# A change to a kernel

A Trainium2 kernel in raw Bass for eight cores. Each change is traced through the code before it is run; then its result is given, and at the end why.

## The inputs

From the reference program:

~~~python
kernel_name = 'mk_prb_d1_jaxref_1024_1d85bb'
def setup_inputs(seed: int = 0):
    np.random.seed(seed)
    _w = jnp.asarray
    def _L0_attn_setup():
        import jax, jax.numpy as jnp
        import numpy as np
        B, T, DM, H, D = (2, 4096, 1024, 16, 64)
        HD = H * D
        PHASE_SCALE = 10.0
        def _multiscale_phasors(num_heads, head_dim):
            d = np.arange(head_dim, dtype=np.float32) / head_dim
            base = 10000.0 ** (-d)
            head_scale = 2.0 ** (-np.arange(num_heads, dtype=np.float32))
            return jnp.asarray(2.0 * np.pi * head_scale[:, None] * base[None, :], dtype=jnp.float32)
        def _holo_fused_step(v, binder, probe):
            mem = jnp.cumsum(v * binder, axis=1)
            t = v.shape[1]
            scale = jnp.sqrt(jnp.arange(1, t + 1, dtype=jnp.float32))[None, :, None, None]
            return jnp.real(mem * probe) / scale
        key = jax.random.key(seed)
        k0, k1, k2, k3 = jax.random.split(key, 4)
        x = jax.random.normal(k0, (B, T, DM), jnp.float32)
        Wk = jax.random.normal(k1, (DM, HD), jnp.float32) / np.float32(np.sqrt(DM))
        Wv = jax.random.normal(k2, (DM, HD), jnp.float32) / np.float32(np.sqrt(DM))
        Wo = jax.random.normal(k3, (HD, DM), jnp.float32) / np.float32(np.sqrt(HD))
        gate = jnp.full((H, 2), 0.5, jnp.float32)
        freqs = _multiscale_phasors(H, D)
        return {'x': x, 'Wk': Wk, 'Wv': Wv, 'Wo': Wo, 'gate': gate, 'freqs': freqs}
    _L0_attn_in = _L0_attn_setup()
    def _L0_ffn_setup():
        import jax, jax.numpy as jnp
        import numpy as np
        NUM_EXPERTS = 8
        N_EMBD = 1024
        D_FF = 4 * N_EMBD
        B, S = (4, 2048)
        key = jax.random.key(seed)
        ks = jax.random.split(key, 6)
        x = jax.random.normal(ks[0], (B, S, N_EMBD), dtype=jnp.float32)
        gate_w = jax.random.normal(ks[1], (N_EMBD, NUM_EXPERTS), dtype=jnp.float32) * 0.02
        w1 = jax.random.normal(ks[2], (NUM_EXPERTS, N_EMBD, D_FF), dtype=jnp.float32) * 0.02
        b1 = jnp.zeros((NUM_EXPERTS, D_FF), dtype=jnp.float32)
        w2 = jax.random.normal(ks[3], (NUM_EXPERTS, D_FF, N_EMBD), dtype=jnp.float32) * 0.02
        b2 = jnp.zeros((NUM_EXPERTS, N_EMBD), dtype=jnp.float32)
        return {'x': x, 'gate_w': gate_w, 'w1': w1, 'b1': b1, 'w2': w2, 'b2': b2}
    _L0_ffn_in = _L0_ffn_setup()
    _d = {
        "L0_attn_x": _L0_attn_in["x"],
        "L0_attn_Wk": _L0_attn_in["Wk"],
        "L0_attn_Wv": _L0_attn_in["Wv"],
        "L0_attn_Wo": _L0_attn_in["Wo"],
        "L0_attn_gate": _L0_attn_in["gate"],
        "L0_attn_freqs": _L0_attn_in["freqs"],
        "L0_ffn_gate_w": _L0_ffn_in["gate_w"],
        "L0_ffn_w1": _L0_ffn_in["w1"],
        "L0_ffn_b1": _L0_ffn_in["b1"],
        "L0_ffn_w2": _L0_ffn_in["w2"],
        "L0_ffn_b2": _L0_ffn_in["b2"],
    }
    _x0 = _d["L0_attn_x"]
    _d["L0_attn_x"] = jax.random.normal(jax.random.fold_in(jax.random.key(seed), 1), (4, 4096, 1024), dtype=_x0.dtype)
    del _x0
    return _d
~~~

## The kernel

This version passes the check below. Parts that the changes do not touch are left out, as marked.

~~~python
import contextlib
import numpy as np
import ml_dtypes
import concourse.bass as bass
import concourse.mybir as mybir
from concourse.bass_utils import run_bass_kernel_spmd
F32 = mybir.dt.float32
BF16 = mybir.dt.bfloat16
I32 = mybir.dt.int32
AF = mybir.ActivationFunctionType
ALU = mybir.AluOpType
AX = mybir.AxisListType
P = 128
KT = 8
DM = KT * P
NCT = 32
DFF = NCT * P
NE = 8
NLT = 16
TOWN = NLT * P
# ... lines 21 to 31 stand in the diff
C2 = 0.0019353071795864769
PI_LO = 3.1415925025939941
PI_HALF = 1.5707963267948966
PSC = 10.0 * INV_2PI
TURN = 6.283184
class Line:
    def __init__(self, sem):
        self.sem, self.n, self.q = sem, 0, []
    def op(self, fn, *toks):
        self.n += 1
        self.q.append((toks, fn, self.sem, 1))
        return (self.sem, self.n)
    def quiet(self, fn, *toks):
        self.q.append((toks, fn, None, 0))
    def dma(self, slot, fn, *toks):
        slot.n += 16
        self.q.append((toks, fn, slot.sem, 16))
        return (slot.sem, slot.n)
    def run(self, eng):
        seen = {}
        for toks, fn, sem, step in self.q:
            for tok in toks:
                if tok is not None and seen.get(id(tok[0]), 0) < tok[1]:
                    seen[id(tok[0])] = tok[1]
                    eng.wait_ge(tok[0], tok[1])
# ... lines 57 to 59 left out
class Slot:
    def __init__(self, sem):
        self.sem, self.n = sem, 0
    def tok(self):
        return (self.sem, self.n)
def build_program():
    nc = bass.Bass("TRN2", target_bir_lowering=False)
    ein = lambda nm, shp, dt=F32: nc.dram_tensor(nm, shp, dt, kind="ExternalInput")
    xown = ein("xown", [TOWN, DM])
    xfh = ein("xfh", [TOWN, DM])
    wk = ein("wk", [DM, DM])
    wv = ein("wv", [DM, DM])
    wo = ein("wo", [DM, DM])
    w1 = ein("w1", [NE, DM, DFF])
    w2 = ein("w2", [NE, DFF, DM])
    cf_d = ein("cf", [P, 640])
    cb_d = ein("cb", [P, 384], BF16)
    tau_d = ein("tau", [1, LR])
# ... lines 78 to 85 stand in the diff
        size = cols * (4 if dt in (F32, I32) else 2)
        if off is None:
            off = at[0]
            at[0] += (size + 31) // 32 * 32
        return nc.alloc_sbuf_tensor_at(nm, [P, cols], dt, offset=off), off
    wks, final_off = sb("wks", KT * DM, BF16)
    wvs, _ = sb("wvs", KT * DM, BF16)
    rot, _ = sb("rot", KT * 2 * LR)
    cs = []
    cs_off = at[0]
    for k in range(NCS):
# ... lines 97 to 113 stand in the diff
    xsr, xsr_off = sb("xsr", 3 * DM, BF16)
    yr = xsr
    xnb = [sb("xnb%d" % k, DM, BF16, xsr_off + 2048 * k)[0] for k in range(3)]
# ... lines 117 to 127 stand in the diff
    cf, _ = sb("cfs", 640)
    cb, _ = sb("cbs", 384, BF16)
    gws = cf[:, 576:640]
    tau, tau_off = sb("tau_s", LR)
    one, _ = sb("one", 8)
    st, _ = sb("st", 2 * 12)
    mv, _ = sb("mv", 2 * 4)
    al, _ = sb("al", KT * 8)
    cpos, _ = sb("cpos", KT * 2)
    cas, _ = sb("cas", KT * 2)
    bnd, _ = sb("bnd", KT * 2)
    m2, _ = sb("m2", 4)
    m4, _ = sb("m4", 2)
# ... lines 141 to 144 left out
    ohp, _ = sb("ohp", NLT * 2 * NE, BF16)
    rd4, _ = sb("rd4", 64)
    wtok, _ = sb("wtok", NLT)
    wall, _ = sb("wall", NLT)
    pall, _ = sb("pall", NLT)
    ball, _ = sb("ball", NLT)
    base, _ = sb("base", 1)
# ... lines 152 to 162 stand in the diff
    onesb = cb[:, 256:384]
    ps = lambda nm: es.enter_context(nc.psum_tensor(nm, [P, CH], F32))
    yb = [ps("yb%d" % k) for k in range(4)]
    wb = [ps("wb%d" % k) for k in range(4)]
    bank_free = [()] * 4
    bank_at = [0]
    def bank():
        k = bank_at[0] % 4
        bank_at[0] += 1
        return k, wb[k], bank_free[k]
    sem = lambda nm: es.enter_context(nc.semaphore(nm))
    T, V, S = Line(sem("t")), Line(sem("v")), Line(sem("s"))
    Y, G = Line(sem("y")), Line(sem("g"))
    slot = lambda nm: Slot(sem("d_" + nm))
    d_set = slot("set")
    d_xt = [slot("xt%d" % k) for k in range(4)]
    d_xr = [slot("xr%d" % k) for k in range(3)]
# ... lines 180 to 190 stand in the diff
    t_set = Y.dma(d_set, lambda e: e.dma_start(cb[:], cb_d[:, :]))
    t_set = Y.dma(d_set, lambda e: e.dma_start(
        tau[:], ap(tau_d, 0, [[0, P], [1, LR]])))
    for k, val in enumerate((MAGIC, PI_HALF, 0.0, 1e-5)):
        V.op(lambda e, k=k, val=val: e.memset(one[:, k:k + 1], val))
    V.op(lambda e: e.memset(cpos[:], 0.0))
    V.op(lambda e: e.memset(cas[:], 0.0))
    V.op(lambda e: e.memset(bnd[:], 0.0))
# ... lines 199 to 206 stand in the diff
    rv3 = lambda half: ap(rot, half * LR, [[KT * 2 * LR, P], [2 * LR, KT], [1, LR]])
    t_r = [None]
    def rotor(j):
        q = slice(j * LR, (j + 1) * LR)
        r = rot[:, (2 * j + 1) * LR:(2 * j + 2) * LR]
        t = V.op(lambda e: e.tensor_scalar(
            pth[:, q], tau[:], cf[:, FC + j:FC + j + 1], None, ALU.mult), t_set)
        t = V.op(lambda e: e.tensor_scalar(
            pn[:, q], pth[:, q], INV_2PI, MAGIC, ALU.mult, ALU.add), t)
        t = V.op(lambda e: e.tensor_scalar(pn[:, q], pn[:, q], MAGIC, None, ALU.subtract), t)
# ... lines 217 to 226 left out
    t_a = V.op(lambda e: e.tensor_scalar(col(2), col(2), PI_LO, -PI_LO, ALU.min, ALU.max), t)
# ... lines 228 to 230 left out
        t2 = S.op(lambda e: e.activation(col(3), col(2), AF.Abs), t_a)
# ... lines 232 to 241 left out
    w3 = lambda t_: ap(t_, 0, [[KT * DM, P], [DM, KT], [1, DM]])
    wsrc = lambda t_: ap(t_, 0, [[DM, P], [DM * P, KT], [1, DM]])
    pieces = []
    for e_ in range(NE):
# ... lines 246 to 252 left out
    ring_tok = {}
# ... lines 254 to 261 left out
        ring_tok[n] = G.dma(d_ring[k], lambda e: e.dma_start(
            ap(ring[k], 0, [[8 * CH, P], [b, a], [1, b]]), src), *toks)
    x_at = [0]
    xt_free = [None] * 4
    st_free = [None] * 2
    nf_free = [()] * 2
    fx_free = [None] * 2
# ... lines 269 to 292 left out
        xt_free[s4] = V.op(lambda e: e.tensor_scalar(
            dst[:], xt[s4][:], mv[:, m:m + 1], mv[:, m + 2:m + 3],
            ALU.subtract, ALU.mult), t, *free)
        return xt_free[s4]
    xr_free = [None] * 3
    lg_t, tr_t = {}, {}
    def rows_own(i, t_nf):
        k3 = i % 3
# ... lines 301 to 305 left out
    def turn_own(i, t_nf):
        s2 = i % 2
        got = []
        for h in range(2):
            kb, b, free = bank()
            for a in range(4):
                kt = 4 * h + a
                f = lambda e, a=a, kt=kt, b=b: e.transpose(
                    b[:, a * P:(a + 1) * P], xnf[s2][:, kt * P:(kt + 1) * P], ident)
                if a < 3:
                    T.quiet(f, t_nf, t_set, *free)
                else:
                    t_tr = T.op(f)
            got.append((kb, b, t_tr))
        return got
# ... lines 321 to 345 stand in the diff
        t = V.op(lambda e: e.tensor_scalar(q(1), pall[:, cols], first, 0.0,
# ... lines 347 to 358 stand in the diff
        for a in range(3):
            t_m = T.op(lambda e, a=a: e.matmul(
                acc[a][0:RT, 0:2 * NE], poh[i][:, a * RT:(a + 1) * RT],
                ohp[:, i * 2 * NE:(i + 1) * 2 * NE], start=(i == 0), stop=(i == NLT - 1)), t)
        return t_m
    def take_lists(t_m):
        h = lambda a: idh[0:RT, a * NE:(a + 1) * NE]
        for a in range(3):
# ... lines 367 to 374 stand in the diff
        W = n * NE
        t8 = lambda t_: ap(t_, 0, [[12 * NE, P], [NE, n], [1, NE]])
        by_e = lambda t_: ap(t_, 0, [[12 * NE, P], [1, n], [n, NE]])
        fix = lambda c: ap(cf, c, [[640, P], [0, n], [1, NE]])
        b, _ = lgp(i0)
        lg = ap(b, 0, [[CH, P], [NE, n], [1, NE]])
        cols = slice(i0, i0 + n)
        t = V.op(lambda e: e.reduce_max(rd4[:, 0:n], lg, axis=AX.X), lg_t[i0 + n - 1])
        t_d = V.op(lambda e: e.tensor_tensor(t8(ra), lg, row8(rd4, 0, n), ALU.subtract), t)
        t_e = S.op(lambda e: e.activation(rc[:, 0:W], ra[:, 0:W], AF.Exp), t_d)
# ... lines 385 to 387 left out
        t_m = V.op(lambda e: e.memset(ap(rm, 0, [[12 * NE, P], [n, NE]]), 0.0), t_ini, t_inc[0])
        t_o = V.op(lambda e: e.tensor_tensor(
            by_e(ohb), t8(rb), row8(rd4, 16, n), ALU.is_equal), t, t_m)
        t_i = V.op(lambda e: e.tensor_tensor_scan(
            inc[:, 0:W], rm[:, 0:W], ohb[:, 0:W], 0.0, ALU.mult, ALU.add), t_o)
        kb, b3, free = bank()
# ... lines 394 to 405 left out
        bank_free[kb] = (t,)
        t = V.op(lambda e: e.reduce_sum(pall[:, cols], by_e(ra), axis=AX.X), t)
        for i in range(i0, i0 + n):
            t_m = lines_up(i, pall[:, i:i + 1], t, t_io[0])
        if i0 + n == NLT:
            take_lists(t_m)
        else:
            m = NLT - n
            t_inc[0] = V.op(lambda e: e.tensor_copy(
                ap(car, 0, [[12 * NE, P], [m, NE], [1, m]]),
                ap(inc, n - 1, [[12 * NE, P], [n, NE], [0, m]])), t_i)
        t = V.op(lambda e: e.tensor_tensor(t8(rb), ap(ohb, 0, [[12 * NE, P], [1, n], [n, NE]]),
                                           fix(EC), ALU.mult), t)
# ... lines 419 to 425 stand in the diff
            T.quiet(lambda e: e.matmul(b4[:, 0:NE], onesb, last(car, n), start=True, stop=False),
                    *free)
            t_p = T.op(lambda e: e.matmul(b4[:, 0:NE], onesb, last(inc, n),
# ... lines 429 to 434 stand in the diff
    chunk_buf = lambda ci: (stg if ci in (1, 3) else xT)
    buf_free = {0: (), 1: ()}
    x_ready = {}
    def fh_norm(*fs):
        for f in fs:
            k, t_x = loaded.pop(0)
            fh_k[f] = (k, stats(k, t_x))
        for f in fs:
            fh_k[f] = (fh_k[f][0], rstd(*fh_k[f]))
        for f in fs:
            k, t = fh_k[f]
            nf_t[f] = norm(k, fxn[f % 2], t, fx_free[f % 2])
            pull()
    fh_k, nf_t = {}, {}
    def turn_rows(f):
        s2, ci, tt = f % 2, f // 4, f % 4
        kb, b, free = bank()
        bb = b[:].bitcast(BF16)
        for kt in range(KT):
            fn = lambda e, kt=kt: e.transpose(
                bb[:, kt * P:(kt + 1) * P], fxn[s2][:, kt * P:(kt + 1) * P], identb)
            if kt < KT - 1:
                T.quiet(fn, nf_t[f], t_set, *free)
            else:
                t_tr = T.op(fn)
        fx_free[s2] = t_tr
        dst = ap(chunk_buf(ci), tt * P, [[KT * CH, P], [CH, KT], [1, P]])
        t_e = S.op(lambda e: e.activation(
            dst, bb.rearrange("p (k t) -> p k t", k=KT), AF.Identity),
            t_tr, *buf_free[ci % 2 if ci < 4 else 0])
        bank_free[kb] = (t_e,)
        x_ready[ci] = (t_e,)
    def load_rows(i):
        f = NLT + i
        nf_t[f] = Y.dma(d_rw[f % 2], lambda e: e.dma_start(
            fxn[f % 2][:], xr_d[i * P:(i + 1) * P, :]), fx_free[f % 2],
            *[d.tok() for d in d_xr])
    def own_turn(i):
        turn_rows(NLT + i)
        if i + 2 < NLT:
# ... lines 475 to 481 stand in the diff
        src = chunk_buf(ci)
        toks = []
        banks = []
        for w_ in (wks, wvs):
            kb, b, free = bank()
            for kt in range(KT):
                fn = lambda e, kt=kt, w_=w_, b=b: e.matmul(
                    b[:], w_[:, kt * DM + j * P:kt * DM + (j + 1) * P],
                    src[:, kt * CH:(kt + 1) * CH], start=(kt == 0), stop=(kt == KT - 1))
                if kt < KT - 1:
# ... lines 492 to 498 left out
        free = body_t.get(s - NCS)
# ... lines 500 to 502 left out
        bank_free[k0] = (t_u,)
        v_t[s] = S.op(lambda e: e.activation(vb[sl][:], b1[:], AF.Identity), toks[1])
        bank_free[k1] = (v_t[s],)
# ... lines 506 to 519 left out
        t2 = V.op(lambda e: e.tensor_scalar(m2[:, 3:4], re, nsa(j), None, ALU.mult))
# ... lines 521 to 526 left out
        first = ap(cs[sl], 0, [[2 * CW, P], [CW, 2]])
# ... lines 528 to 556 left out
        body_t[s] = t_e
# ... lines 558 to 562 left out
    def outs(s):
        c, j, sl = s // 8 - 4, s % 8, s % NCS
        t = edge(s)
        W = 4 * CH
# ... lines 567 to 580 left out
        t_b = V.op(lambda e: e.tensor_tensor(a3, v3, bind, ALU.mult), t)
# ... lines 582 to 589 left out
        t_a = scan(3 * CH, CH, cas[:, 2 * j + 1:2 * j + 2], t_b)
        t = rotate(j, pp[:, CH + LR - 1:CH + LR], pp[:, 2 * CH - 1:2 * CH], t0)
        last = ap(pp, 3 * CH - 1, [[W, P], [CH, 2]])
        carry_t[0] = V.op(lambda e: e.tensor_copy(cas[:, 2 * j:2 * j + 2], last), t_a)
        t1 = V.op(lambda e: e.scalar_tensor_tensor(
            p3, p3, cf[:, GP + j:GP + j + 1], r3, ALU.mult, ALU.mult), t)
        t2 = V.op(lambda e: e.scalar_tensor_tensor(
            a3, a3, cf[:, GA + j:GA + j + 1], probe, ALU.mult, ALU.mult), carry_t[0])
        body_t[s] = t2
        q2 = lambda off: ap(pp, off, [[W, P], [CH, 2], [1, LR]])
        t1 = V.op(lambda e: e.tensor_tensor(q2(0), q2(0), q2(LR), ALU.add), t1)
# ... lines 601 to 608 stand in the diff
    def unit(s):
        if s >= 1:
            sins(s - 1)
        t_u = kv(s) if s < 64 else None
        parts = body(s - 1) if s >= 1 else iter((0, 0))
        next(parts)
        if s < 64:
# ... lines 616 to 646 stand in the diff
    def load_xs(e_):
        for a in range(3):
            xs_t[e_] = G.dma(d_xs, lambda e, a=a: e.indirect_dma_start(
                out=xsr[0:RT, a * DM:(a + 1) * DM], out_offset=None, in_=xr_d[:, :],
                in_offset=bass.IndirectOffsetOnAxis(
                    ap=idx[0:RT, a * NE + e_:a * NE + e_ + 1], axis=0)),
                t_idx[0], *[d.tok() for d in d_xr], *xsr_free[0])
    xsT_t = {}
    def turn_xs(e_):
        for k0 in range(0, KT, 3):
            ks = range(k0, min(KT, k0 + 3))
            kb, b, free = bank()
            bb = b[:].bitcast(BF16)
            for kt in ks:
                for a in range(3):
                    fn = lambda e, kt=kt, a=a, bb=bb, k0=k0: e.transpose(
                        bb[:, (kt - k0) * CAP + a * RT:(kt - k0) * CAP + (a + 1) * RT],
                        xsr[0:RT, a * DM + kt * P:a * DM + (kt + 1) * P], cb[0:RT, 0:RT])
                    if kt == ks[-1] and a == 2:
                        t_m = T.op(fn)
                    else:
                        T.quiet(fn, xs_t[e_], *free)
            m = len(ks)
            t_s = S.op(lambda e, k0=k0, m=m, bb=bb: e.activation(
                xsT[:, k0 * CAP:(k0 + m) * CAP], bb[:, 0:m * CAP], AF.Identity),
                t_m, xsT_free[0])
            bank_free[kb] = (t_s,)
        xsr_free[0] = (t_m,)
        xsT_t[e_] = t_s
    hT_free = [None]
    h_t = {}
    yb_free = [None] * 4
    yT_t = {}
    yr_t = {}
# ... lines 681 to 709 left out
    def y_rows(e_, h):
        for a in range(3):
            kb, b, free = bank()
            bb = b[:].bitcast(BF16)
            for d in range(4):
                fn = lambda e, d=d, a=a, bb=bb: e.transpose(
                    bb[0:RT, d * P:(d + 1) * P],
                    yT[:, (4 * h + d) * CAP + a * RT:(4 * h + d) * CAP + (a + 1) * RT], identb)
                if d < 3:
                    T.quiet(fn, yT_t[h], *free)
                else:
                    t_m = T.op(fn)
            t_s = S.op(lambda e, bb=bb, a=a: e.activation(
                yr[0:RT, a * DM + h * CH:a * DM + (h + 1) * CH], bb[0:RT, 0:CH], AF.Identity),
                t_m, *xsr_free[0])
            bank_free[kb] = (t_s,)
# ... lines 726 to 734 stand in the diff
        for h in range(2):
            for kc in range(NCT):
                n = e_ * 16 + 8 + h * 4 + kc // 8
                k = n % NRING
                for d in range(4):
                    fn = lambda e, d=d, kc=kc, k=k: e.matmul(
                        yb[d][:, 0:CAP],
                        ring[k][:, (kc % 8) * CH + d * P:(kc % 8) * CH + (d + 1) * P],
                        hT[:, kc * CAP:(kc + 1) * CAP], start=(kc == 0), stop=(kc == NCT - 1))
                    if kc == NCT - 1 or (d == 3 and kc % 8 == 7):
                        t_m = T.op(fn, ring_tok[n], h_t[kc])
                        if kc == NCT - 1:
                            yd_t[d] = t_m
                    else:
                        T.quiet(fn, ring_tok[n], h_t[kc], yb_free[d] if kc == 0 else None)
                if kc % 8 == 7:
                    feed(t_m)
                if kc == NCT - 1:
                    for d in range(4):
                        m = 4 * h + d
                        yT_t[h] = S.op(lambda e, d=d, m=m: e.activation(
                            yT[:, m * CAP:(m + 1) * CAP], yb[d][:, 0:CAP], AF.Identity,
                            bias=cf[:, B2 + e_ * KT + m:B2 + e_ * KT + m + 1]),
                            yd_t[d], yTr_t.get(h))
                        yb_free[d] = yT_t[h]
                for fn in at_kc.get(h * NCT + kc, ()):
# ... lines 761 to 785 stand in the diff
    st_t = {}
    def begin(n):
        if n < NLT:
            k, t_x = loaded.pop(0)
            st_t[n] = (k, stats(k, t_x))
    def end(n):
        if n < NLT:
# ... lines 793 to 799 stand in the diff
        pull()
        begin(i + 1)
        got = turn_own(i, t_nf)
# ... lines 803 to 902 stand in the diff
            load_xs(e_)
            turn_xs(e_)
# ... lines 905 to 917 stand in the diff
                T.run(e)
            @block.vector
            def _(e):
                V.run(e)
            @block.scalar
            def _(e):
                S.run(e)
# ... lines 925 to 935 stand in the diff
        for x in lines + all_slots:
            if x.n:
                nc.gpsimd.sem_inc(x.sem, -x.n)
# ... lines 939 to 960 left out
def host_inputs(core, x_full, Wk, Wv, Wo, gate, freqs, gate_w, w1, b1, w2, b2):
    b, half = core // 2, core % 2
    f32 = np.float32
    own0 = half * TOWN
    Dh = freqs.shape[1]
    col = lambda vec: np.ascontiguousarray(vec.reshape(-1, P).T).astype(f32)
    tg = np.arange(own0, own0 + TOWN, dtype=f32)
    cf = np.zeros((P, 640), f32)
    cf[:, 0:128] = np.eye(P, dtype=f32)
    cf[:, 128:136] = col(freqs.reshape(-1))
    cf[:, 136:144] = col(np.repeat(gate[:, 0], Dh))
# ... lines 972 to 981 stand in the diff
    cb = np.zeros((P, 384), f32)
    cb[:, 0:128] = np.eye(P, dtype=f32)
    cb[:, 128:256] = np.triu(np.ones((P, P), f32), 1) - 1.0
    cb[:, 256:384] = 1.0
    return {
        "xown": np.ascontiguousarray(x_full[b, own0:own0 + TOWN]),
        "xfh": np.ascontiguousarray(x_full[b, 0:TOWN]),
        "wk": Wk, "wv": Wv, "wo": Wo, "w1": w1, "w2": w2,
        "cf": cf, "cb": cb.astype(ml_dtypes.bfloat16),
        "tau": np.arange(LR, dtype=f32)[None, :],
        "io": np.arange(CAP, dtype=f32)[None, :],
    }
def kernel(L0_attn_x, L0_attn_Wk, L0_attn_Wv, L0_attn_Wo, L0_attn_gate,
# ... lines 995 to 997 left out
    f32 = np.float32
    x = np.asarray(L0_attn_x, f32)
    args = [np.asarray(a, f32) for a in (
        L0_attn_Wk, L0_attn_Wv, L0_attn_Wo, L0_attn_gate, L0_attn_freqs,
        L0_ffn_gate_w, L0_ffn_w1, L0_ffn_b1, L0_ffn_w2, L0_ffn_b2)]
    in_maps = [host_inputs(c, x, *args) for c in range(8)]
    res = run_bass_kernel_spmd(nc, in_maps, core_ids=list(range(8)))
    out = np.empty(x.shape, f32)
    for c in range(8):
        b, half = c // 2, c % 2
        out[b, half * TOWN:(half + 1) * TOWN] = res.results[c]["out"]
    return out
~~~

## The check

Each version is built for the chip and then run in the instruction-level simulator with its race detector on. The run must end, and the outputs must be finite and agree with the reference within bounds. A version can fail by a data race, a semaphore race, a deadlock, NaN or inf, wrong values, a read of memory that it has not written, or a refusal by the build. The simulator fills memory that was never written with NaN and refuses most reads of bytes that still belong to an earlier tile.

## Change 1, to the kernel above

~~~diff
--- before.py
+++ after.py
@@ -21,11 +21,13 @@
 RT = 96
 CAP = 3 * RT
 XROWS = NE * CAP
-ZROW = XROWS
+LAST = (NE - 1) * CAP
 CH = 512
 LR = 256
 NRING = 6
 NCS = 3
+NRES = 13
+NYG = 4
 MAGIC = 12582912.0
 INV_2PI = 0.15915493667125702
 C1 = 6.28125
@@ -78,8 +80,9 @@
     io_d = ein("io", [1, CAP])
     out_d = nc.dram_tensor("out", [TOWN, DM], F32, kind="ExternalOutput")
     xr_d = nc.dram_tensor("xr", [TOWN, DM], BF16)
-    y_d = nc.dram_tensor("ys", [XROWS + 1, DM], BF16)
-    att_d = nc.dram_tensor("att", [TOWN, DM], BF16)
+    y_d = nc.dram_tensor("ys", [1 + LAST, DM], BF16)
+    ym_d = nc.dram_tensor("ym", [1 + XROWS, DM], BF16)
+    wt_d = nc.dram_tensor("wt", [TOWN, 1], F32)
     es = contextlib.ExitStack()
     at = [16512]
     def sb(nm, cols, dt=F32, off=None):
@@ -97,17 +100,16 @@
         cs.append(sb("cs%d" % k, 2 * (CH + 1))[0])
     vb = [sb("vb%d" % k, CH, BF16)[0] for k in range(NCS)]
     xT, _ = sb("xT", KT * CH, BF16)
-    assert at[0] - final_off >= 16 * 4096
-    resf = [sb("resf%d" % i, DM, F32, final_off + 4096 * i)[0] for i in range(NLT)]
+    wos = sb("wos", KT * DM, BF16, final_off)[0]
+    assert at[0] - final_off >= 2 * KT * DM + 4096 * NRES
+    resf = [sb("resf%d" % i, DM, F32, final_off + 2 * KT * DM + 4096 * i)[0]
+            for i in range(NRES)]
     ring = []
     ring_off = at[0]
     for k in range(NRING):
         ring.append(sb("ring%d" % k, 8 * CH, BF16)[0])
-    yg = [sb("yg%d" % i, DM, BF16, ring_off + 2048 * i)[0] for i in range(NLT)]
     hT, hT_off = sb("hT", NCT * CAP, BF16)
-    xn32 = [sb("xn32%d" % k, DM, F32, hT_off + 4096 * k)[0] for k in range(2)]
-    poh = [sb("poh%d" % i, CAP, BF16, hT_off + 8192 + 2 * CAP * i)[0] for i in range(NLT)]
-    assert 8192 + 2 * CAP * NLT <= 2 * NCT * CAP
+    xn32 = sb("xn32", KT * CH, F32, hT_off)[0]
     xsT, xsT_off = sb("xsT", KT * CAP, BF16)
     yT, yT_off = sb("yT", KT * CAP, BF16)
     iot = sb("iot", CAP, F32, yT_off)[0]
@@ -117,11 +119,13 @@
     pp, pp_off = sb("pp", 4 * CH)
     pth = sb("pth", KT * LR, F32, pp_off)[0]
     pn = sb("pn", KT * LR, F32, cs_off)[0]
-    wos, r1 = sb("wos", KT * DM, BF16)
-    z = [sb("z%d" % k, KT * CH, BF16)[0] for k in range(2)]
-    atb = [sb("atb%d" % k, DM, BF16)[0] for k in range(2)]
-    fxn = [sb("fxn%d" % k, DM, BF16)[0] for k in range(2)]
-    attf = [sb("attf%d" % i, DM, BF16, r1 + 2048 * i)[0] for i in range(NLT)]
+    lgT = sb("lgT", CH, F32, cs_off + 4 * KT * LR)[0]
+    r1 = at[0]
+    z = [sb("z%d" % k, KT * CH, BF16)[0] for k in range(4)]
+    yg = [sb("yg%d" % k, DM, BF16)[0] for k in range(NYG)]
+    fxn = yg[2:]
+    poh = [sb("poh%d" % i, CAP, BF16, r1 + 24576 + 2 * CAP * i)[0] for i in range(NLT)]
+    assert 2 * CAP * NLT <= 8192 + 4096
     xt = [sb("xt%d" % k, DM, F32, r1 + 4096 * k)[0] for k in range(4)]
     xnf = [sb("xnf%d" % k, DM, F32, r1 + 16384 + 4096 * k)[0] for k in range(2)]
     stg = sb("stg", KT * CH, BF16, r1 + 24576)[0]
@@ -152,11 +156,15 @@
     flag, _ = sb("flag", 2, I32)
     gidx, _ = sb("gidx", NLT, I32)
     idx, _ = sb("idx", 3 * NE, I32)
+    idl, _ = sb("idl", 3, I32)
+    idz, _ = sb("idz", 3)
+    w7, _ = sb("w7", 3)
+    wtT, _ = sb("wtT", P)
     idh, _ = sb("idh", 3 * NE)
     zrow, _ = sb("zrow", 64, BF16)
     assert at[0] <= nc.sbuf_usable_end, at[0]
     ident = cf[:, 0:128]
-    FC, GP, GA, RS, BM, PC, TI, DESC, EC = 128, 136, 144, 152, 168, 169, 176, 192, 200
+    FC, GP, GA, RS, BM, PC, TR, TI, DESC, EC = 128, 136, 144, 152, 168, 169, 170, 176, 192, 200
     B1, B2 = 208, 464
     identb = cb[:, 0:128]
     trib = cb[:, 128:256]
@@ -180,11 +188,10 @@
     d_rw = [slot("rw%d" % k) for k in range(2)]
     d_io, d_wkv, d_wo, d_xs, d_ys = [slot(n) for n in ("io", "wkv", "wo", "xs", "ys")]
     d_ring = [slot("ring%d" % k) for k in range(NRING)]
-    d_at = [slot("at%d" % k) for k in range(2)]
-    d_af = [slot("af%d" % k) for k in range(NLT)]
-    d_rf = [slot("rf%d" % k) for k in range(NLT)]
-    d_yg = [slot("yg%d" % k) for k in range(NLT)]
-    d_z, d_out = slot("z"), slot("out")
+    d_rf = [slot("rf%d" % k) for k in range(NRES)]
+    d_out = [slot("out%d" % k) for k in range(NRES)]
+    d_yg = [slot("yg%d" % k) for k in range(NYG)]
+    d_z, d_wt, d_w7, d_og, d_fin = [slot(n) for n in ("z", "wt", "w7", "og", "fin")]
     def ap(t, off, dims):
         return bass.AP(t, off, dims)
     t_set = Y.dma(d_set, lambda e: e.dma_start(cf[:], cf_d[:, :]))
@@ -199,8 +206,9 @@
     V.op(lambda e: e.memset(rm[:], 1.0))
     t_ini = V.op(lambda e: e.memset(zrow[:], 0.0))
     c_magic, c_half, c_zero = one[:, 0:1], one[:, 1:2], one[:, 2:3]
-    Y.dma(d_z, lambda e: e.dma_start(
-        ap(y_d, ZROW * DM, [[64, 16], [1, 64]]), zrow[0:16, :]), t_ini)
+    for t_ in (y_d, ym_d):
+        Y.dma(d_z, lambda e, t_=t_: e.dma_start(
+            ap(t_, 0, [[64, 16], [1, 64]]), zrow[0:16, :]), t_ini)
     def load_iota(*toks):
         return Y.dma(d_io, lambda e: e.dma_start(
             iot[:], ap(io_d, 0, [[0, P], [1, CAP]])), *toks)
@@ -321,25 +329,42 @@
     def put_own(i, got):
         ev = []
         for h, (kb, b, t_tr) in enumerate(got):
-            t_f = S.op(lambda e, h=h, b=b: e.activation(
-                xn32[i % 2][:, h * CH:(h + 1) * CH], b[:], AF.Identity), t_tr, lg_t.get(i - 2))
+            dst = ap(xn32, 4 * h * CH + (i % 4) * P, [[KT * CH, P], [CH, 4], [1, P]])
+            t_f = S.op(lambda e, d=dst, b=b: e.activation(
+                d, ap(b, 0, [[CH, P], [P, 4], [1, P]]), AF.Identity), t_tr, xn32_free[0])
             bank_free[kb] = (t_f,)
             ev.append(t_f)
         return ev
+    xn32_free, lgT_free = [None], [None]
     lgp = lambda i: (yb[0], i * NE) if i < 12 else (yb[1], (i - 12) * NE)
-    def logits(i, ev):
-        b, c = lgp(i)
+    def logits(i0, n, ev):
+        kb, b, free = bank()
+        c = slice((i0 % 4) * P, (i0 % 4 + n) * P)
         for kt in range(KT):
             f = lambda e, kt=kt: e.matmul(
-                b[:, c:c + NE], xn32[i % 2][:, kt * P:(kt + 1) * P],
-                gws[:, kt * NE:(kt + 1) * NE], start=(kt == 0), stop=(kt == KT - 1))
+                b[0:NE, c], gws[:, kt * NE:(kt + 1) * NE],
+                xn32[:, kt * CH + c.start:kt * CH + c.stop],
+                start=(kt == 0), stop=(kt == KT - 1))
             if kt < KT - 1:
-                T.quiet(f, ev[kt // 4])
+                T.quiet(f, *ev, *free)
             else:
-                lg_t[i] = T.op(f)
+                t_l = T.op(f)
+        if i0 + n in (4, 8, 12):
+            xn32_free[0] = t_l
+        t_c = S.op(lambda e: e.activation(lgT[0:NE, c], b[0:NE, c], AF.Identity),
+                   t_l, lgT_free[0])
+        bank_free[kb] = (t_c,)
+        return i0, n, t_c
+    def turn_logits(i0, n, t_c):
+        for i in range(i0, i0 + n):
+            b, c = lgp(i)
+            lg_t[i] = T.op(lambda e, b=b, c=c, i=i: e.transpose(
+                b[:, c:c + NE], lgT[0:NE, (i % 4) * P:(i % 4 + 1) * P], cf[0:NE, 0:NE]), t_c)
+        if i0 < 12:
+            lgT_free[0] = lg_t[i]
     def row8(t_, off, n):
         return ap(t_, off, [[64, P], [1, n], [0, NE]])
-    def slots(cols, first, t):
+    def slots(cols, first, t, below=XROWS):
         n = cols.stop - cols.start
         q = lambda k: rd4[:, k * n:(k + 1) * n]
         V.op(lambda e: e.tensor_scalar(q(0), pall[:, cols], first, None, ALU.subtract), t)
@@ -347,12 +372,11 @@
                                            ALU.subtract, ALU.is_ge))
         t = V.op(lambda e: e.scalar_tensor_tensor(
             q(1), q(0), float(CAP), q(1), ALU.is_lt, ALU.mult), t)
-        t2 = V.op(lambda e: e.tensor_tensor(q(2), q(0), ball[:, cols], ALU.add))
-        V.op(lambda e: e.tensor_tensor(wtok[:, cols], wall[:, cols], q(1), ALU.mult), t)
+        V.op(lambda e: e.tensor_tensor(q(2), q(0), ball[:, cols], ALU.add))
+        t = V.op(lambda e: e.tensor_tensor(wtok[:, cols], wall[:, cols], q(1), ALU.mult), t)
         t = V.op(lambda e: e.scalar_tensor_tensor(
-            q(3), q(2), float(ZROW), q(1), ALU.subtract, ALU.mult), t2)
-        return V.op(lambda e: e.tensor_scalar(
-            gidx[:, cols], q(3), float(ZROW), None, ALU.add), t)
+            q(1), ball[:, cols], float(below), q(1), ALU.is_le, ALU.mult), t)
+        return V.op(lambda e: e.tensor_tensor(gidx[:, cols], q(2), q(1), ALU.mult), t)
     acc = [yb[0], yb[2], yb[3]]
     def lines_up(i, place, *toks):
         t = V.op(lambda e: e.tensor_scalar(poh[i][:], iot[:], place, None, ALU.is_equal), *toks)
@@ -367,8 +391,16 @@
             t = V.op(lambda e, a=a: e.tensor_scalar(
                 h(a), acc[a][0:RT, NE:2 * NE], float(P), None, ALU.mult), t_m)
         for a in range(3):
-            t_idx[0] = V.op(lambda e, a=a: e.tensor_tensor(
-                idx[0:RT, a * NE:(a + 1) * NE], acc[a][0:RT, 0:NE], h(a), ALU.add), t)
+            t = V.op(lambda e, a=a: e.tensor_tensor(
+                h(a), acc[a][0:RT, 0:NE], h(a), ALU.add), t)
+        t_idx[0] = V.op(lambda e: e.tensor_scalar(
+            idx[0:RT, :], idh[0:RT, :], 1.0, 0.0, ALU.subtract, ALU.max), t)
+    def last_lists():
+        l3 = ap(idh, NE - 1, [[3 * NE, RT], [NE, 3]])
+        t = V.op(lambda e: e.scalar_tensor_tensor(
+            idz[0:RT, :], l3, 0.0, cf[0:RT, TR:TR + 3], ALU.is_equal, ALU.mult), t_idx[0])
+        return V.op(lambda e: e.scalar_tensor_tensor(
+            idl[0:RT, :], l3, 1.0, idz[0:RT, :], ALU.subtract, ALU.add), t)
     t_idx, t_io = [None], [None]
     t_inc = [None]
     def route(i0, n):
@@ -419,7 +451,7 @@
         t1 = V.op(lambda e: e.reduce_sum(rd4[:, 0:n], t8(rc), axis=AX.X), t_e)
         V.op(lambda e: e.reciprocal(wall[:, cols], rd4[:, 0:n]), t1)
         t2 = V.op(lambda e: e.reduce_sum(ball[:, cols], t8(rb), axis=AX.X), t)
-        t_gi = slots(cols, 0.0, t2)
+        t_gi = slots(cols, 0.0, t2, LAST)
         if i0 + n == NLT:
             kb, b4, free = bank()
             last = lambda t_, w: ap(t_, w - 1, [[12 * NE, P], [w, NE]])
@@ -429,6 +461,7 @@
                                           start=False, stop=True))
             t = V.op(lambda e: e.reduce_max(rd4[:, 0:1], b4[:, 0:NE], axis=AX.X), t_p, t_gi)
             bank_free[kb] = (t,)
+            last_lists()
             t_gi = V.op(lambda e: e.tensor_scalar(
                 flag[:, 0:1], rd4[:, 0:1], float(CAP), None, ALU.is_gt), t)
         return t_gi
@@ -475,7 +508,7 @@
             load_rows(i + 2)
     CW = CH + 1
     sin_t, cos_t, rneg_t, v_t, body_t = {}, {}, {}, {}, {}
-    z_t, z_free = {}, {0: (), 1: ()}
+    z_t = {}
     t_wkv = [None]
     def kv(s):
         ci, j, sl = s // 8, s % 8, s % NCS
@@ -601,8 +634,8 @@
         t2 = V.op(lambda e: e.tensor_tensor(
             pp[:, 2 * CH:3 * CH], pp[:, 2 * CH:3 * CH], pp[:, 3 * CH:4 * CH], ALU.add), t2)
         z_t[(c, j)] = V.op(lambda e: e.tensor_tensor(
-            ap(z[c % 2], j * CH, [[KT * CH, P], [LR, 2], [1, LR]]), q2(0),
-            ap(pp, 2 * CH, [[W, P], [LR, 2], [1, LR]]), ALU.add), t2, *z_free[c % 2])
+            ap(z[c], j * CH, [[KT * CH, P], [LR, 2], [1, LR]]), q2(0),
+            ap(pp, 2 * CH, [[W, P], [LR, 2], [1, LR]]), ALU.add), t2)
         yield
     def body(s):
         return sums(s) if s < 32 else outs(s)
@@ -616,31 +649,44 @@
             rneg(s, t_u)
         next(parts)
     t_wo = [None]
-    at_tok = {}
+    rf_t, out_t, yg_t = {}, {}, {}
     def load_wo():
-        t_wo[0] = G.dma(d_wo, lambda e: e.dma_start(w3(wos), wsrc(wo)), *xt_free)
-    def wo_part(c, tt, h):
-        i = 4 * c + tt
-        k3 = i % 2
+        t_wo[0] = G.dma(d_wo, lambda e: e.dma_start(w3(wos), wsrc(wo)), *buf_free[0])
+    def load_x(i):
+        k = i % NRES
+        rf_t[i] = Y.dma(d_rf[k], lambda e: e.dma_start(
+            resf[k][:], xown[i * P:(i + 1) * P, :]), body_t[63], out_t.get(i - NRES))
+    def wo_part(i, h):
+        c, tt, k = i // 4, i % 4, i % NRES
         kb, b, free = bank()
         for j in range(KT):
             fn = lambda e, j=j: e.matmul(
-                b[:], z[c % 2][:, j * CH + tt * P:j * CH + (tt + 1) * P],
+                b[:], z[c][:, j * CH + tt * P:j * CH + (tt + 1) * P],
                 wos[:, j * DM + h * CH:j * DM + (h + 1) * CH],
                 start=(j == 0), stop=(j == KT - 1))
             if j < KT - 1:
                 T.quiet(fn, t_wo[0], z_t[(c, j)], *free)
             else:
                 t_m = T.op(fn, z_t[(c, j)])
-        if tt == 3 and h == 1:
-            z_free[c % 2] = (t_m,)
-        t_s = S.op(lambda e: e.activation(
-            atb[k3][:, h * CH:(h + 1) * CH], b[:], AF.Identity, scale=cf[:, RS + i:RS + i + 1]),
-            t_m, at_tok.get(i - 2), *buf_free[1])
-        bank_free[kb] = (t_s,)
+        q = resf[k][:, h * CH:(h + 1) * CH]
+        t_a = V.op(lambda e: e.scalar_tensor_tensor(
+            q, b[:], cf[:, RS + i:RS + i + 1], q, ALU.mult, ALU.add), t_m, rf_t[i])
+        bank_free[kb] = (t_a,)
         if h == 1:
-            at_tok[i] = Y.dma(d_at[k3], lambda e: e.dma_start(
-                att_d[i * P:(i + 1) * P, :], atb[k3][:]), t_s)
+            add_rows(i, y_d, t_a)
+            if i + NRES < NLT:
+                load_x(i + NRES)
+    def add_rows(i, rows, t_a):
+        k, g = i % NRES, i % NYG
+        t_g = G.dma(d_yg[g], lambda e: e.indirect_dma_start(
+            out=yg[g][:], out_offset=None, in_=rows[:, :],
+            in_offset=bass.IndirectOffsetOnAxis(ap=gidx[:, i:i + 1], axis=0)),
+            d_ys.tok(), d_z.tok(), t_gi[0], yg_t.get(i - NYG), *fx_free)
+        yg_t[i] = V.op(lambda e: e.scalar_tensor_tensor(
+            resf[k][:], yg[g][:], wtok[:, i:i + 1], resf[k][:], ALU.mult, ALU.add), t_g, t_a)
+        out_t[i] = Y.dma(d_out[k], lambda e: e.dma_start(
+            out_d[i * P:(i + 1) * P, :], resf[k][:]), yg_t[i])
+    t_gi = [None]
     xs_t = {}
     xsr_free = [()]
     xsT_free = [None]
@@ -726,9 +772,9 @@
             yr_t[h] = t_s
         yTr_t[h] = t_m
     yTr_t = {}
-    def store_y(e_):
+    def store_y(e_, to):
         Y.dma(d_ys, lambda e: e.dma_start(
-            ap(y_d, e_ * CAP * DM, [[DM, RT], [RT * DM, 3], [1, DM]]),
+            ap(to, (1 + e_ * CAP) * DM, [[DM, RT], [RT * DM, 3], [1, DM]]),
             ap(yr, 0, [[3 * DM, RT], [DM, 3], [1, DM]])), yr_t[0], yr_t[1])
         xsr_free[0] = (d_ys.tok(),)
     def stage2(e_, at_kc):
@@ -761,25 +807,47 @@
                     fn()
         hT_free[0] = t_m
     yd_t = {}
-    def load_last():
-        for i in range(NLT):
-            rf_t[i] = Y.dma(d_rf[i], lambda e, i=i: e.dma_start(
-                resf[i][:], xown[i * P:(i + 1) * P, :]), body_t[63], *buf_free[0])
-            t_a = Y.dma(d_af[i], lambda e, i=i: e.dma_start(
-                attf[i][:], att_d[i * P:(i + 1) * P, :]), at_tok[i], *z_free[1])
-            rf_t[i] = V.op(lambda e, i=i: e.tensor_tensor(
-                resf[i][:], resf[i][:], attf[i][:], ALU.add), rf_t[i], t_a)
-    rf_t = {}
-    def combine(t_gi):
-        for i in range(NLT):
-            t_g = G.dma(d_yg[i], lambda e, i=i: e.indirect_dma_start(
-                out=yg[i][:], out_offset=None, in_=y_d[:, :],
-                in_offset=bass.IndirectOffsetOnAxis(ap=gidx[:, i:i + 1], axis=0)),
-                d_ys.tok(), d_z.tok(), t_gi, hT_free[0])
-            t = V.op(lambda e, i=i: e.scalar_tensor_tensor(
-                resf[i][:], yg[i][:], wtok[:, i:i + 1], resf[i][:], ALU.mult, ALU.add),
-                t_g, rf_t[i])
-            Y.dma(d_out, lambda e, i=i: e.dma_start(out_d[i * P:(i + 1) * P, :], resf[i][:]), t)
+    og_t = [None, None]
+    def weights_last():
+        kb, b, free = bank()
+        t = T.op(lambda e: e.transpose(b[0:NLT, 0:P], wtok[:], ident), t_gi[0], *free)
+        t = S.op(lambda e: e.activation(wtT[0:NLT, :], b[0:NLT, 0:P], AF.Identity), t)
+        bank_free[kb] = (t,)
+        t = Y.dma(d_wt, lambda e: e.dma_start(ap(wt_d, 0, [[P, NLT], [1, P]]), wtT[0:NLT, :]), t)
+        for a in range(3):
+            og_t[0] = G.dma(d_w7, lambda e, a=a: e.indirect_dma_start(
+                out=w7[0:RT, a:a + 1], out_offset=None, in_=wt_d[:, :],
+                in_offset=bass.IndirectOffsetOnAxis(
+                    ap=idx[0:RT, a * NE + NE - 1:a * NE + NE], axis=0)), t)
+    def fetch_last():
+        for a in range(3):
+            og_t[1] = G.dma(d_og, lambda e, a=a: e.indirect_dma_start(
+                out=resf[a][0:RT, :], out_offset=None, in_=out_d[:, :],
+                in_offset=bass.IndirectOffsetOnAxis(
+                    ap=idx[0:RT, a * NE + NE - 1:a * NE + NE], axis=0)),
+                *[d.tok() for d in d_out])
+    def last_rows(h):
+        for a in range(3):
+            kb, b, free = bank()
+            bb = b[:].bitcast(BF16)
+            for d in range(4):
+                fn = lambda e, d=d, a=a, bb=bb: e.transpose(
+                    bb[0:RT, d * P:(d + 1) * P],
+                    yT[:, (4 * h + d) * CAP + a * RT:(4 * h + d) * CAP + (a + 1) * RT], identb)
+                if d < 3:
+                    T.quiet(fn, yT_t[h], *free)
+                else:
+                    t_m = T.op(fn)
+            q = resf[a][0:RT, h * CH:(h + 1) * CH]
+            t_v = V.op(lambda e, a=a, bb=bb, q=q: e.scalar_tensor_tensor(
+                q, bb[0:RT, 0:CH], w7[0:RT, a:a + 1], q, ALU.mult, ALU.add), t_m, *og_t)
+            bank_free[kb] = (t_v,)
+            if h == 1:
+                G.dma(d_fin, lambda e, a=a: e.indirect_dma_start(
+                    out=out_d[:, :], out_offset=bass.IndirectOffsetOnAxis(
+                        ap=idl[0:RT, a:a + 1], axis=0),
+                    in_=resf[a][0:RT, :], in_offset=None,
+                    bounds_check=TOWN - 1, oob_is_err=False), t_v)
     for _ in range(4):
         pull()
     t_io[0] = load_iota()
@@ -793,7 +861,11 @@
             st_t[n] = (st_t[n][0], rstd(*st_t[n]))
     begin(0)
     end(0)
-    waiting = None
+    evs, turning = {}, None
+    groups = {3: (0, 4), 7: (4, 4), 11: (8, 4), 14: (12, 3), 15: (15, 1)}
+    def group(i):
+        i0, n = groups[i]
+        return logits(i0, n, [t for k in range(i0, i0 + n) for t in evs[k]])
     for i in range(NLT):
         k, t = st_t[i]
         t_nf = norm(k, xnf[i % 2], t, *nf_free[i % 2])
@@ -803,100 +875,112 @@
         t_b = rows_own(i, t_nf)
         nf_free[i % 2] = (t_b, got[1][2])
         end(i + 1)
-        ev = put_own(i, got)
-        if waiting:
-            logits(*waiting)
-        waiting = (i, ev)
-        if i in (1, 4, 7, 10):
+        if turning:
+            turn_logits(*turning)
+            turning = None
+        if i - 1 in groups:
+            turning = group(i - 1)
+        evs[i] = put_own(i, got)
+        if i in (1, 4, 7, 9):
             feed(loaded[-1][1])
-        if i == 12:
+        if i == 11:
             G.dma(d_wkv, lambda e: e.dma_start(w3(wks), wsrc(wk)), loaded[-1][1])
         if i == 13:
             route(0, 12)
         if 2 <= i < 2 + KT:
             rotor(i - 2)
-    logits(*waiting)
+    late = group(NLT - 1)
+    turn_logits(*turning)
+    turn_logits(*late)
     t_wkv[0] = G.dma(d_wkv, lambda e: e.dma_start(w3(wvs), wsrc(wv)))
-    t_gi = route(12, 4)
-    xsT_free[0] = t_gi
-    yb_free[:] = [t_gi] * 4
+    fh_norm(0, 1)
+    turn_rows(0)
+    turn_rows(1)
+    t_gi[0] = route(12, 4)
+    xsT_free[0] = t_gi[0]
+    yb_free[:] = [t_gi[0]] * 4
     load_xs(0)
     for _ in range(NRING - 4):
         feed()
     rotor_sines()
-    fh_norm(0, 1)
+    fh_norm(2, 3)
+    turn_rows(2)
+    turn_rows(3)
+    fh_norm(4, 5)
     turn_xs(0)
     U = lambda s: lambda: unit(s)
     L = lambda i, *nxt: lambda: (turn_rows(i), fh_norm(*nxt) if nxt else None)
     O = lambda i: lambda: own_turn(i)
-    W = lambda c: [lambda tt=tt, h=h: wo_part(c, tt, h) for tt in range(4) for h in range(2)]
+    W = lambda a, b: [lambda i=i, h=h: wo_part(i, h) for i in range(a, b) for h in range(2)]
     US = lambda a, b: [U(s) for s in range(a, b)]
     OS = lambda c: [O(4 * c + a) for a in range(4)]
     mix = lambda a, b: [x for p in zip(a, b) for x in p]
     two = lambda: (load_rows(0), load_rows(1))
+    load_xs_all = lambda: [load_x(i) for i in range(NRES)]
     first = {
-        0: [L(0), L(1, 2, 3), L(2), L(3, 4, 5)] + US(0, 4),
-        1: mix([L(8), L(9, 10, 11), L(10), L(11, 12, 13)], US(12, 16)),
+        0: mix(US(0, 4), [L(4), L(5, 6, 7), L(6), L(7, 8, 9)]),
+        1: US(12, 16) + [L(12), U(16), L(13, 14, 15), U(17)],
         2: mix(US(24, 28), OS(0)),
         3: US(34, 38),
-        4: mix(W(0)[:4], US(41, 45)) + W(0)[4:],
-        5: mix(W(1)[:4], US(49, 53)) + W(1)[4:],
-        6: mix(W(2)[:4], US(57, 61)) + W(2)[4:],
-        7: W(3),
+        4: US(41, 45),
+        5: US(49, 53),
+        6: US(57, 61),
+        7: W(0, 11),
     }
     second = {
-        0: mix(US(4, 8), [L(4), L(5, 6, 7), L(6), L(7, 8, 9)]) + US(8, 12),
-        1: mix(US(16, 20), [L(12), L(13, 14, 15), L(14), L(15)]) + [two, load_wo] + US(20, 24),
+        0: US(4, 8) + [L(8), L(9, 10, 11), U(8), L(10), U(9), L(11, 12, 13), U(10), U(11)],
+        1: [L(14), U(18), L(15), U(19), two, weights_last] + US(20, 24),
         2: US(28, 34),
         3: US(38, 40) + OS(1) + US(40, 41),
         4: US(45, 48) + OS(2) + US(48, 49),
         5: US(53, 56) + OS(3) + US(56, 57),
-        6: US(61, 65),
-        7: [],
+        6: US(61, 64) + [load_wo, U(64), load_xs_all],
+        7: W(11, 16),
     }
     def spread(items, n, fixed=()):
         out = {}
+        for k, x in fixed:
+            out.setdefault(k, []).append(x)
         for k, x in enumerate(items):
             out.setdefault((2 * k + 1) * n // (2 * len(items)), []).append(x)
-        for k, x in fixed:
-            out.setdefault(k, []).append(x)
         return out
     for e_ in range(NE):
         fix = []
         if e_ > 0:
-            fix.append((2, lambda e_=e_: (y_rows(e_ - 1, 1), store_y(e_ - 1))))
+            fix.append((2, lambda e_=e_: (y_rows(e_ - 1, 1), store_y(e_ - 1, y_d))))
         if e_ + 1 < NE:
             fix.append((9, lambda e_=e_: load_xs(e_ + 1)))
         stage1(e_, spread(first[e_], NCT, fix))
-        fix = [(NCT + 5, lambda e_=e_: y_rows(e_, 0))]
         if e_ + 1 < NE:
-            fix.append((20, lambda e_=e_: turn_xs(e_ + 1)))
+            fix = [(NCT + 5, lambda e_=e_: y_rows(e_, 0)),
+                   (20, lambda e_=e_: turn_xs(e_ + 1))]
+            stage2(e_, spread(second[e_], 2 * NCT, fix))
         else:
-            fix.append((4, load_last))
-        stage2(e_, spread(second[e_], 2 * NCT, fix))
-    y_rows(NE - 1, 1)
-    store_y(NE - 1)
-    combine(t_gi)
+            stage2(e_, spread(second[e_], NCT - 4, [(NCT, fetch_last),
+                                                    (NCT + 16, lambda: last_rows(0))]))
+    last_rows(1)
     def more():
         bank_free[:] = [()] * 4
         yb_free[:] = [None] * 4
-        for x in (h_t, yT_t, yr_t, yTr_t, ring_tok):
+        for x in (h_t, yT_t, yr_t, yTr_t, ring_tok, rf_t, out_t, yg_t):
             x.clear()
         ring_at[0] = 0
         xsr_free[0] = ()
-        t_idx[0] = None
+        t_idx[0], fx_free[:] = None, [None] * 2
         all_ = slice(0, NLT)
         t = V.op(lambda e: e.tensor_scalar(base[:], base[:], float(CAP), None, ALU.add))
-        t_gi = slots(all_, base[:, 0:1], t)
+        t_gi[0] = slots(all_, base[:, 0:1], t)
         t_i = load_iota()
         for i in range(NLT):
-            t_m = lines_up(i, rd4[:, i:i + 1], t_gi, t_i)
+            t_m = lines_up(i, rd4[:, i:i + 1], t_gi[0], t_i)
         take_lists(t_m)
         xsT_free[0], hT_free[0] = t_idx[0], t_m
         yb_free[:] = [t_idx[0]] * 4
-        for i in range(NLT):
-            rf_t[i] = Y.dma(d_rf[i], lambda e, i=i: e.dma_start(
-                resf[i][:], out_d[i * P:(i + 1) * P, :]))
+        def load_out(i):
+            rf_t[i] = Y.dma(d_rf[i % NRES], lambda e: e.dma_start(
+                resf[i % NRES][:], out_d[i * P:(i + 1) * P, :]), out_t.get(i - NRES))
+        for i in range(NRES):
+            load_out(i)
         for _ in range(NRING):
             feed()
         for e_ in range(NE):
@@ -905,13 +989,16 @@
             stage1(e_, {})
             stage2(e_, {NCT + 5: [lambda e_=e_: y_rows(e_, 0)]})
             y_rows(e_, 1)
-            store_y(e_)
-        combine(t_gi)
+            store_y(e_, ym_d)
+        for i in range(NLT):
+            add_rows(i, ym_d, rf_t[i])
+            if i + NRES < NLT:
+                load_out(i + NRES)
     lines = [T, V, S, Y, G]
-    all_slots = ([d_set, d_io, d_wkv, d_wo, d_xs, d_ys, d_z, d_out] + d_xt + d_xr + d_rw
-                 + d_ring + d_at + d_af + d_rf + d_yg)
+    all_slots = ([d_set, d_io, d_wkv, d_wo, d_xs, d_ys, d_z, d_wt, d_w7, d_og, d_fin]
+                 + d_xt + d_xr + d_rw + d_ring + d_rf + d_out + d_yg)
     def flush():
-        done = d_out.tok()
+        done = [d.tok() for d in d_out + [d_fin] if d.n]
         with nc.Block() as block:
             @block.tensor
             def _(e):
@@ -925,11 +1012,13 @@
             @block.gpsimd
             def _(e):
                 G.run(e)
-                e.wait_ge(*done)
+                for tok in done:
+                    e.wait_ge(*tok)
             @block.sync
             def _(e):
                 Y.run(e)
-                e.wait_ge(*done)
+                for tok in done:
+                    e.wait_ge(*tok)
     def rewind():
         nc.all_engine_barrier()
         nc.gpsimd.dma_reset()
@@ -972,10 +1061,11 @@
     cf[:, 144:152] = col(np.repeat(gate[:, 1], Dh))
     cf[:, 152:168] = col((1.0 / np.sqrt(tg + 1.0)).astype(f32))
     cf[:, 168] = float(half)
-    cf[:, 169] = np.arange(P, dtype=f32)
+    cf[:, 169] = 1.0 + np.arange(P, dtype=f32)
+    cf[:, 170:173] = TOWN + 1 + np.arange(P, dtype=f32)[:, None] + RT * np.arange(3, dtype=f32)
     cf[:, 176:192] = np.arange(NLT, dtype=f32)[None, :]
     cf[:, 192:200] = np.arange(NE, 0, -1, dtype=f32)[None, :]
-    cf[:, 200:208] = CAP * np.arange(NE, dtype=f32)[None, :]
+    cf[:, 200:208] = 1 + CAP * np.arange(NE, dtype=f32)[None, :]
     cf[:, 208:464] = col(b1.reshape(-1))
     cf[:, 464:528] = col(b2.reshape(-1))
     cf[:, 576:640] = gate_w.reshape(KT, P, NE).transpose(1, 0, 2).reshape(P, KT * NE)
~~~

### Trace

1. Hunks in order.
- Constants: `ZROW` goes; `LAST`=2016, `NRES`=13, `NYG`=4 arrive.
- DRAM: `y_d` has 2017 rows, `ym_d` 2305, and `wt_d` is new; `att_d` goes.
- SBUF: `wos` lies over `wks`, with 13 `resf` behind it. `xn32` is one buffer in `hT`. `lgT` lies in the cs area. There are four `z` and four `yg`, with `fxn = yg[2:]`, and `poh` is at r1+24576.
- Small tiles `idl`, `idz`, `w7`, `wtT`; new slots.
- Row 0 of both y tensors is zeroed.
- Logits are computed transposed in groups, then turned into `yb`. `slots`, `take_lists` and `last_lists` use indices from 1.
- `wo_part` adds straight into `resf`; `add_rows` gathers; the last expert is scattered. The schedule, `more` and `flush` follow.

2. Space. The final area holds wks 16384, wvs 16384, rot 16384, three cs of 4128, vb 3072 and xT 8192, which is 72800. The need is 16384+53248=69632, so the assert holds. `lgT` ends at cs_off+10240, below 12384. The r1 block was 16384+16384+4096+4096=40960 and is now 32768+8192=40960. The small tiles add 32+32+32+512=608 bytes. The total from 16512 through the printed tiles is about 228512, against 229376 if the limit is 224 KiB. Lines 141-144 are left out, so the total cannot be formed exactly.

3. Does `poh` collide with anything? 16·576=9216 bytes reach r1+33792, across `stg`, `z[3]` and half of `yg[0]`. `turn_rows(4)` writes `stg` on ScalarE with an empty `buf_free[1]`. It waits `t_tr`, a TensorE token issued after route(12,4)'s `lines_up` matmuls. The Trainium skill's TensorE page says matmuls start and end in program order, so the read is over. `yg[0]` is written only after `*fx_free`, later TensorE tokens. `z[3]` comes from outs(56..63), after VectorE has waited on far later TensorE tokens.

4. `xn32`. At i=4, `group(3)` runs before `put_own(4)` and sets `xn32_free`; `put_own` 4..7 wait for it. At i=15, logits(12,3) reads columns 0..383 of each 512 and `put_own(15)` writes 384..511, which is disjoint. `lgT`: group 0 is turned at i=5 and the next write is at i=8, under `lgT_free`. The late group writes only 384..511 while 12..14 wait to be turned.

5. Are the logits there when `route` needs them? Group 11 is computed at i=12 and turned at i=13, before `route(0, 12)`, so `lg_t[11]` exists. Tiles 12..15 go to `yb[1]`, while the open accumulation is in `yb[0]`, `yb[2]`, `yb[3]`. No `first_mm` clear reaches it. Shapes: gws [128,8] by [128,512] gives [8,512], one bank; each transpose gives [128,8].

6. Indices. EC is 1+288e, and `ball <= 2016` keeps e≤6 (1729) and drops e=7 (2017) to row 0. `gidx` = place+ball in 1..2016, the rows of `store_y` at (1+e·288). `wtok` is computed before the extra mask, so expert 7 keeps its weight. The rewrite of `q(1)` waits for the `wtok` op. The dtype of `rb` is left out; 289 would not fit bf16, but nothing printed makes it bf16. List values are 1+p (at most 128, exact in bf16) + 128i, empty slots 0. `idx`=max(v-1,0). `idl` for an empty slot is 2048+p+96a, above 2047, dropped by `bounds_check=TOWN-1`, and all real ones are distinct.

7. Chunk order. `L(8)` follows U(7), so xT is free under `buf_free[0]`. `L(12)` follows U(15) for stg. Rows 4..7 are turned in first[0] before U(8), and 12..15 in second[1] before U(24). `fh_norm(4,5)` follows turn_rows(2), (3) and waits `fx_free`. `two` follows `L(15)`, so its DMAs wait for the last `fxn` readers.

8. `load_wo` comes after U(63) and waits `buf_free[0]`; its setter is in left-out lines, but kv(63) is issued. `wos` covers exactly `wks`. `load_x` waits `body_t[63]`, set in U(64), the preceding item. That VectorE op reads `probe` and follows the reads of rot and vb; its chain includes both projections of kv(63). Later ops of outs(63) touch `pp` and `z[3]`, outside `resf`.

9. Could the first gather miss expert 6? 22 items over 32 land at 0, 2, 3... The item at 2 is wo_part(0,1), which calls `add_rows(0)`. `spread` now appends fixed items first, so `store_y(6, y_d)` precedes it and `d_ys.tok()` includes it. load_x(13) waits `out_t[0]`, which `add_rows(0)` set just before. `yg` reuse waits `yg_t[i-4]`. VectorE takes one PSUM operand and one SBUF tensor, which is legal.

10. Last expert. second[7] has 10 items over 28, the last at 19·28//20=26. `fetch_last` at 32 thus sees all sixteen stores, 13..15 included, and waits every `d_out`. That closes both the DRAM read and the overwrite of `resf[0..2]`. `last_rows(0)` at 48 has `yT_t[0]`. The VectorE op waits `*og_t`, full counts 48 on `d_w7` and `d_og`, so a partial count cannot pass. Scatter a=0 cannot overtake gather a=2 for the same reason. `wt_d` is [16,128] written flat, token = 128i+p, with the gather after `d_wt` completes.

11. Removed waits: `z_free` is unnecessary with four `z`; `at_tok` and `attf` go with `att_d`. `z[0]` and `z[1]` overlie `xt`, whose loads VectorE consumed earlier. Every token names an already issued operation, so the queues have no cycle.

12. `more`: `base` grows by 288; `gidx` goes up to 2304 in `ym_d` with 2305 rows; all eight experts are stored before `add_rows`. `poh[14..15]` under `yg[0]` are read before `d_ys` completes, and the gather waits that. `flush` waits each used `d_out` and `d_fin`; `all_slots` contains every new slot, so the rewind resets them.

13. Weighing: no fault found. The riskiest new access is the last expert's read-modify-write of `out_d`, closed by `*[d.tok() for d in d_out]` and `*og_t`. What remains is the left-out scratch dtype and the tight SBUF total. The forecast is a pass.

Verdict before the run: it passes the check (chance of passing: 82 in 100).

### Result

The version passed the check. It also gave the right result on a Trainium2 chip.

## Why change 1 passed

A near version failed with a data race:

~~~text
RaceCondition: Single-core race (core 0)
WRITE(xn32_74) without proper synchronization with prior op READ(xn32_74) which is PE instruction #41, but this WRITE is only synchronized with PE instructions through #36.
Prior Instruction I-209 :  PE Matmult out=[dt.float32@wb2_set:[[512, 8], [1, 512]]] in=[dt.float32@xn32_74_set:[[4096, 128], [1, 512]], dt.float32@cfs_117_set+576:[[640, 128], [1, 8]]] start_tensor_calc=True stop_tensor_calc=False tile_size=(128, 32) tile_position=(0, 0) 
[cut]
~~~

From that version to this one (the hunks that bear on the fault; 10 others are left out):

~~~diff
--- before.py
+++ after.py
@@ -873,5 +876,4 @@
         nf_free[i % 2] = (t_b, got[1][2])
         end(i + 1)
-        evs[i] = put_own(i, got)
         if turning:
             turn_logits(*turning)
@@ -879,4 +881,5 @@
         if i - 1 in groups:
             turning = group(i - 1)
+        evs[i] = put_own(i, got)
         if i in (1, 4, 7, 9):
             feed(loaded[-1][1])
~~~

The easiest place to break is the single `xn32`, which holds four tiles and is refilled while its logits may be pending. At i=4 the passing loop issues `turning = group(i - 1)` before `evs[i] = put_own(i, got)`. Thus `logits(0, 4, ...)` has already executed `xn32_free[0] = t_l`, and `put_own(4)` waits for its last matmul.

The near version called `put_own` first. At trip 4 `xn32_free[0]` was still `None`, and the writes waited only for tile 4's transposes.

The message fits by count. Five tiles of eight transposes make 40 PE instructions, so #41 is the kt=0 logits matmul. #36 is the fourth transpose of tile 4, the token that half h=0 waits on. The blamed write is therefore likely `put_own(4)`, h=0, into columns 0..127 of kt 0..3, while #41 reads columns 0..511 of kt=0. Ten `bank()` calls precede the group, which gives `wb2`, as printed.

The rule comes from the message and the code: ScalarE and PE are separate queues, and a token taken before it is set orders nothing. The near write could replace tile 0 before the PE reads it, so harm on a chip is likely, though not run.

The trace in hindsight. The forecast was right. Step 4 decided it: "group(3) runs before put_own(4) and sets xn32_free" is exactly the order that the near version reversed. Step 13 ranked the `out_d` read-modify-write as the riskiest access instead. Step 7 is wrong in one detail: it puts the turning of rows 12..15 in `second[1]`, but `L(12)` and `L(13, 14, 15)`, which turn rows 12 and 13, stand in `first[1]`, and only rows 14 and 15 are turned in `second[1]`. All four still come before U(24), so its conclusion holds. Step 2 could not form the SBUF total because of left-out lines; its printed sum of 228512 recounts, and the accepted build settles the fit. Step 6 left the dtype of `rb` open and step 8 the setter of `buf_free[0]`; the pass found no fault at either. Whether the simulated run entered `more` is not printed, so step 12 rests on the code alone.

To carry over. When several small buffers become one shared buffer guarded by a recorded token, run the issuing loop by hand at the first reuse. Check that the call that records the reader's token comes before the call that takes it for the next write.
